# A change to a kernel

A Trainium2 kernel in raw Bass. Each change is traced through the code before it is run; then its result is given, and at the end why.

## The inputs

From the reference program:

~~~python
kernel_name = 'mk_gps_d1_gnn_r32_c95ee0'
~~~

The reference program's inputs, by name, type and shape:

~~~text
x: float32 [625, 256]
src: int32 [20000]
dst: int32 [20000]
L0_gnn_Wq: float32 [256, 256]
L0_gnn_bq: float32 [256]
L0_gnn_Wk: float32 [256, 256]
L0_gnn_bk: float32 [256]
L0_gnn_Wv: float32 [256, 256]
L0_gnn_bv: float32 [256]
L0_gnn_Wskip: float32 [256, 256]
L0_gnn_bskip: float32 [256]
L0_gnn_gamma: float32 [256]
L0_gnn_beta_ln: float32 [256]
L0_mix_w_qkv: float32 [1536, 256]
L0_mix_w_out: float32 [256, 512]
L0_mix_b_out: float32 [256]
L0_ffn_ln1_w: float32 [256]
L0_ffn_ln2_w: float32 [256]
L0_ffn_wq: float32 [256, 256]
L0_ffn_wk: float32 [128, 256]
L0_ffn_wv: float32 [128, 256]
L0_ffn_wo: float32 [256, 256]
L0_ffn_router_w: float32 [8, 256]
L0_ffn_w1: float32 [8, 682, 256]
L0_ffn_w2: float32 [8, 256, 682]
L0_ffn_w3: float32 [8, 682, 256]
~~~

## The kernel

This version passes the check below. Parts that the changes do not touch are left out, as marked.

~~~python
import numpy as np
import concourse.bass as bass
from concourse import mybir
from contextlib import ExitStack
fp32 = mybir.dt.float32
bf16 = mybir.dt.bfloat16
fp16 = mybir.dt.float16
i32 = mybir.dt.int32
u32 = mybir.dt.uint32
ALU = mybir.AluOpType
ACT = mybir.ActivationFunctionType
AX = mybir.AxisListType
N, D = 625, 256
NT, TP = 5, 125
KC = D // 128
# ... lines 16 to 19 left out
NG = ET // EG
# ... lines 21 to 23 left out
NE, HID = 8, 682
HH = HID // 2
HC = 3
# ... lines 27 to 40 stand in the diff
            return ctx.enter_context(nc.sbuf_tensor(name, shape, dt))
        def sem(name):
            return ctx.enter_context(nc.semaphore(name))
# ... lines 44 to 52 left out
        NLATE = 5
        late_flat = W13[:, NE - NLATE:NE, :, :].rearrange("p e k n -> p (e k n)")
# ... lines 55 to 57 left out
        X = late_flat[0:TP, 6624:7904].rearrange("p (i n) -> p i n", i=NT)
        cnt = late_flat[0:TP, 7904:11029].rearrange("p (i n) -> p i n", i=NT)
        edgesg = late_flat[0:NG, 7904:7904 + EG * TP].bitcast(i32)
# ... lines 61 to 68 stand in the diff
        rope = CM[0:TP, 1250:1890].rearrange("p (k i c) -> p k i c", k=2, i=NT)
        yat = CM[0:TP, 1890:2402].rearrange("p (u n) -> p u n", u=2)
# ... lines 71 to 82 stand in the diff
        QKV_MEM = sb("QKV_MEM", [128, 3140])
# ... lines 84 to 91 stand in the diff
        srcf = ER[0:TP, 160:320]
        dstrel = ER[0:TP, 320:1120].rearrange("p (b t) -> p b t", b=NT)
        dsti = ER[0:TP, 1120:1280].bitcast(i32)
        srci = ER[0:TP, 1280:1440].bitcast(i32)
        iota16 = ER[0:TP, 1440:1756].bitcast(fp16)[:, 0:N]
        xnT = sb("xnT", [128, KC, N])
# ... lines 98 to 103 stand in the diff
        bqk = sb("bqk", [128, 4])
        ln2r = sb("ln2r", [TP, D])
        ln2 = ln2r[:, :]
        cf = sb("cf", [128, 128 + 160])
# ... lines 108 to 113 stand in the diff
        identb = cbf[0:TP, 256:256 + TP]
        causal = cbf[0:TP, 384:384 + TP]
        powm = sb("powm", [TP, 80])
        st = sb("st", [TP, NT, 6])
        mv = sb("mv", [TP, NT, 2])
        v_eps = sb("v_eps", [TP, 2 * NT])
        rstd = sb("rstd", [TP, 2 * NT])
# ... lines 121 to 125 left out
        crow = sb("crow", [1, 512])
        rr = sb("rr", [1, 920])
        rangei = sb("rangei", [1, 2, NT], i32)
        mn = sb("mn", [TP, 20])
        den = sb("den", [TP, 20])
        rd = sb("rd", [TP, 4])
        mn2 = sb("mn2", [TP, 20])
# ... lines 133 to 145 stand in the diff
            sem(n) for n in ("var1", "rstd1", "xn_done", "xnT_ps", "xnT_done"))
        bq_scaled, qk_ps, qk_done, vs_ps, vs_copied, vs_done = (
            sem(n) for n in ("bq_scaled", "qk_ps", "qk_done", "vs_ps", "vs_copied", "vs_done"))
        gmm_done, gmm_ps, range_done = sem("gmm_done"), sem("gmm_ps"), sem("range_done")
# ... lines 150 to 160 left out
        h_done, hT_ps, hT_done, qkv_ps, qkr_done, vc_done, qkT_ps, qkT_done, qkr_used = (
            sem(n) for n in ("h_done", "hT_ps", "hT_done", "qkv_ps", "qkr_done", "vc_done", "qkT_ps",
                             "qkT_done", "qkr_used"))
        qkv_used = sem("qkv_used")
        S2_ps, max2_done, exp2_done, ET_ps, ET_done, AV2_done, y_done, O2_used = (
            sem(n) for n in ("S2_ps", "max2_done", "exp2_done", "ET_ps", "ET_done", "AV2_done",
                             "y_done", "O2_used"))
# ... lines 168 to 184 stand in the diff
            sp.dma_start(X, x.rearrange("(i p) c -> p i c", p=TP)).then_inc(ld_x, 16)
            sp.dma_start(cf[:, :], c_f32).then_inc(ld_const, 16)
            sp.dma_start(edgesg, edge_groups).then_inc(ld_edges, 16)
            sp.dma_start(crow[:, :], c_row).then_inc(ld_edges, 16)
# ... lines 189 to 200 left out
            sp.dma_start(rope, c_rope).then_inc(ld_const, 16)
            sp.dma_start(wqkv, w_ffn_qkv).then_inc(ld_ffn, 16)
            sp.dma_start(wo[:, :, :], w_ffn_o).then_inc(ld_ffn, 16)
            sp.dma_start(wr[:, :, :], w_router).then_inc(ld_ffn, 16)
# ... lines 205 to 215 stand in the diff
            sp.wait_ge(M2_done, 1)
            for e in range(NE):
                for j in range(2):
                    sp.dma_start(W2[:, e, HC * j:HC * j + 2, :],
                                 w2[e, HH * j:HH * j + 256, :].rearrange("(k p) d -> p k d", p=128)
# ... lines 221 to 242 stand in the diff
            def link(ins):
                steps[0] += 1
                ins.then_inc(link_pool, 1)
# ... lines 246 to 254 stand in the diff
            nc.gpsimd.tensor_scalar(bqk[:, 0:2], bqk[:, 0:2], -1.0 / 8.0, 0.0, ALU.mult, ALU.add).then_inc(bq_scaled, 1)
            pool.wait_ge(wmean_done, 1)
            wk3 = wkv.rearrange("p k (h c) -> p (k h) c", c=C)
            nc.gpsimd.tensor_tensor(wk3, wk3, wmean[:, :].unsqueeze(2).to_broadcast([128, 32, C]),
                                    ALU.subtract).then_inc(wkv_centred, 1)
# ... lines 260 to 278 left out
            for i in range(NT):
                kk = kvc[0:TP, i, 0:512].rearrange("p (h c) -> p h c", c=C)
                nc.gpsimd.tensor_tensor(kk, kk, rkv[:, i, :].unsqueeze(2).to_broadcast([TP, MH, C]),
                                        ALU.mult).then_inc(kv_normed, 1)
            mask(NT - 1)
            pool.wait_ge(varg, 1)
# ... lines 285 to 315 stand in the diff
                act.wait_ge(xnT_ps, i + 1)
                nc.scalar.copy(xnT[:, :, i * TP:(i + 1) * TP],
                               ps[:, i % 2, 0:256].rearrange("p (k n) -> p k n", k=KC)[:, :, 0:TP]).then_inc(xnT_done, 1)
            act.wait_ge(bq_scaled, 1)
            for j in range(8):
                m, (a, b) = j // 2, HALVES[j % 2]
                act.wait_ge(qk_ps, j + 1)
                nc.scalar.activation(gqkT[:, m, a:b], ps[:, 2 + j % 4, 0:b - a], ACT.Identity,
                                     bias=bqk[:, m:m + 1], scale=-0.125 if m < 2 else 1.0).then_inc(qk_done, 1)
# ... lines 325 to 393 left out
            def ffn_ET(n):
# ... lines 395 to 398 left out
                nc.scalar.copy(AT[:, n % 2, 0:i + 1, :],
                               flat(4)[0:TP, 0:640].rearrange("p (j n) -> p j n", j=NT)[:, 0:i + 1, 0:TP]).then_inc(ET_done, 1)
            def ffn_yT(i):
# ... lines 402 to 407 stand in the diff
                if n >= 3:
                    act.wait_ge(ET_ps, n - 2)
                w = TP * (i + 1)
                nc.scalar.activation(E[:, n % 3, 0:w], flat(2 * (n % 2))[0:TP, 0:w], ACT.Exp,
                                     bias=mn2[:, n:n + 1], scale=1.0,
# ... lines 413 to 430 stand in the diff
            def silu(s, j):
# ... lines 432 to 434 left out
                nc.scalar.activation(sl[:, j, :], ps[:, 2 * j, 0:HH], ACT.Silu).then_inc(silu_done, 1)
            def hT_copy(s, j):
# ... lines 437 to 443 stand in the diff
            silu(0, 1)
            with act.Fori(0, iters) as m:
# ... lines 446 to 454 left out
        def _(pe):
            def two_transposes(bank, rows, src_parts=TP):
                for k in range(KC):
                    ins = nc.tensor.transpose(ps[:, bank, 128 * k:128 * k + src_parts],
                                              rows[:, 128 * k:128 * (k + 1)], ident[0:src_parts, 0:src_parts])
                return ins
# ... lines 461 to 486 left out
            def zeros(start):
                nc.tensor.matmul(big, zero16[:, 0:128], zero16, start=start, stop=not start)
                return nc.tensor.matmul(small, zero16[:, 0:128], zero16[:, 0:N - 512], start=start, stop=not start)
# ... lines 490 to 507 left out
            def mix_kv(i):
                if i >= 2:
                    pe.wait_ge(sq_done, i - 1)
                for j in range(2):
                    for k in range(KC):
                        ins = nc.tensor.matmul(ps[0:TP, 2 + 2 * (i % 2) + j, :], xnT[:, k, i * TP:(i + 1) * TP],
# ... lines 514 to 520 stand in the diff
                    pe.wait_ge(vs_copied, i - 1)
                for k in range(KC):
# ... lines 523 to 647 left out
            def ffn_T(n):
# ... lines 649 to 654 stand in the diff
                ins.then_inc(ET_ps, 1)
# ... lines 656 to 664 left out
            def ffn_yT(i):
                pe.wait_ge(y_done, i + 1)
                if i:
                    pe.wait_ge(x2_done, i)
                two_transposes(7, yat[:, i % 2, :]).then_inc(yT_ps, 1)
            def ffn_wo(i):
                pe.wait_ge(yT_done, i + 1)
                if i:
                    pe.wait_ge(x2_done, i)
                for k in range(KC):
# ... lines 675 to 680 stand in the diff
                    pe.wait_ge(exp2_done, n - 1)
# ... lines 682 to 700 left out
                if n >= 2:
# ... lines 702 to 740 stand in the diff
                for g in range(2):
                    for k in range(KC):
# ... lines 743 to 767 left out
            pe.wait_ge(x2_done, NT)
            pe.wait_ge(ld_w, 16 * (NE - NLATE))
# ... lines 770 to 783 stand in the diff
                    e = expert(s)
# ... lines 785 to 791 stand in the diff
                    down(s - 1, e_last)
            gT(2 * iters, 0)
            down(2 * iters, expert(2 * iters))
        @block.vector
        def _(dve):
            steps = [0]
            def link(ins):
                steps[0] += 1
                ins.then_inc(link_dve, 1)
                dve.wait_ge(link_dve, steps[0])
# ... lines 802 to 855 left out
            for b in range(NT):
                first = dve.value_load(rangei[0:1, 0, b:b + 1], min_val=0, max_val=NG - 1)
                last = dve.value_load(rangei[0:1, 1, b:b + 1], min_val=1, max_val=NG)
                with dve.Fori(first, last) as gi:
                    done = dve.snap(seq, min_val=0, max_val=NT * ET)
                    r = ring[:, bass.ds(dve.snap(slot, min_val=0, max_val=SLOTS - 1), 1), :, :].rearrange("p a k n -> p (a k) n")
                    for k in range(EG):
# ... lines 863 to 865 left out
                        nc.vector.tensor_scalar(r[:, k, 640:768], iota16[:, 0:128],
                                                dstrel[:, b, bass.ds(EG * gi + k, 1)], None,
                                                ALU.is_equal).then_inc(oh_built, 1)
# ... lines 869 to 871 left out
# ... lines 872 to 878 stand in the diff
                                                  1.0 / N, None, ALU.mult)
# ... lines 880 to 884 left out
            def gnn_weigh(n):
                dve.wait_ge(exp_done, n + 1)
                nc.vector.tensor_tensor_reduce(out=E[:, n % 3, :], in0=E[:, n % 3, :], in1=cnt[:, n // 4, :], scale=1.0,
                                               scalar=0.0, op0=ALU.mult, op1=ALU.add,
                                               accum_out=den[:, n:n + 1]).then_inc(A_done, 1)
# ... lines 890 to 958 left out
            def ffn_y(i):
# ... lines 960 to 962 left out
                nc.vector.tensor_tensor(yat[:, i % 2, :].rearrange("p (h c) -> p h c", c=C),
                                        ps[0:TP, 6, 0:256].rearrange("p (h c) -> p h c", c=C),
                                        rd[:, :].unsqueeze(2).to_broadcast([TP, H, C]), ALU.mult).then_inc(y_done, 1)
                dve.wait_ge(y_done, i + 1)
                dve.sem_inc(O2_used, 1)
# ... lines 968 to 1080 stand in the diff
        return w.T.reshape(k // 128, 128, n).transpose(1, 0, 2)
# ... lines 1082 to 1090 left out
    ident = np.eye(128, dtype=np.float32)
    c_f32 = np.zeros((128, 288), np.float32)
# ... lines 1093 to 1099 stand in the diff
    c_bf[:, 0:128] = r[:, None] < r[None, :]
# ... lines 1101 to 1106 left out
    c_rope = np.stack([np.concatenate([cos, cos], 1), np.concatenate([-sin, sin], 1)])
    c_row = np.zeros((1, 512), np.float32)
# ... lines 1109 to 1115 left out
    return dict(
# ... lines 1117 to 1133 left out
        c_f32=c_f32,
        c_bf16=c_bf.astype(bf),
# ... lines 1136 to 1141 stand in the diff
    from concourse.bass_utils import run_bass_kernel_spmd as _run
# ... lines 1143 to 1149 left out
~~~

## The check

Each version is built for the chip and then run in the instruction-level simulator with its race detector on. The run must end, and the outputs must be finite and agree with the reference within bounds. A version can fail by a data race, a semaphore race, a deadlock, NaN or inf, wrong values, a read of memory that it has not written, or a refusal by the build. The simulator fills memory that was never written with NaN and refuses most reads of bytes that still belong to an earlier tile.

## Change 1, to the kernel above

~~~diff
--- before.py
+++ after.py
@@ -27,14 +27,17 @@
 HCW = (128, 128, HH - 256)
 MAXB = 17
 NB = MAXB + 1
+CAP = 640
+RW = D + 2
+XROWS = NE * CAP + 128
 EPS = 1e-5
 EPS_RMS = 1e-6
 BIG = 1e30
 def build(nc, x, edge_groups, edge_src, edge_dst, w_gnn, b_gnn_qk, b_gnn_vs, w_mix_kv, w_mix_q,
           w_mix_out, rows, w_ffn_qkv, w_ffn_o, ln1_col, w_router, w13, w2, c_f32, c_bf16, c_iota,
-          c_rope, c_row, out):
-    xg = nc.dram_tensor("xg_scratch", (NB * 128, D), fp32, kind="Internal").ap()
-    yg = nc.dram_tensor("yg_scratch", (MAXB * 128, D), fp32, kind="Internal").ap()
+          c_rope, c_row, c_pad, out):
+    xg = nc.dram_tensor("xg_scratch", (XROWS, RW), fp32, kind="Internal").ap()
+    acc = nc.dram_tensor("acc_scratch", (N + 128, D), fp32, kind="Internal").ap()
     ctx = ExitStack()
     with ctx:
         def sb(name, shape, dt=fp32):
@@ -61,8 +64,8 @@
         dbd = late_flat[:, 11029:11541].rearrange("p (e n) -> p e n", e=4)
         bvs = late_flat[0:TP, 11541:12053]
         M2 = late_flat[:, 12053:12565].rearrange("p (k n) -> p k n", k=KC)
-        zrow = late_flat[:, 12565:12821]
-        rowv = late_flat[0:TP, 12821:13589].rearrange("p (k n) -> p k n", k=3)
+        pad = late_flat[:, 12565:12565 + RW]
+        rowv = late_flat[0:TP, 12823:13591].rearrange("p (k n) -> p k n", k=3)
         gamma, beta, bout = (rowv[:, k, :] for k in range(3))
         CM = sb("CM", [128, 4352])
         AT = CM[0:TP, 0:1250].rearrange("p (u j n) -> p u j n", u=2, j=NT)
@@ -71,12 +74,11 @@
         yT = CM[:, 2402:2902].rearrange("p (u k n) -> p u k n", u=2, k=KC)
         wqkv = CM[:, 2902:3926].rearrange("p (k n) -> p k n", k=KC)
         zero16 = CM[:, 3926:4182].bitcast(fp16)
-        xblk = CM[:, 0:512].rearrange("p (u n) -> p u n", u=2)
-        xTb = CM[:, 512:1024].rearrange("p (u k n) -> p u k n", u=2, k=KC)
-        gb = CM[:, 1024:1024 + 4 * HH].rearrange("p (u j n) -> p u j n", u=2, j=2)
-        hTb = CM[:, 2390:2390 + 768].rearrange("p (j k n) -> p j k n", j=2, k=HC)
-        yb = CM[:, 3158:3158 + 512].rearrange("p (u n) -> p u n", u=2)
-        sl = CM[:, 3670:3670 + 2 * HH].rearrange("p (j n) -> p j n", j=2)
+        xblk = CM[:, 0:2 * RW].rearrange("p (u n) -> p u n", u=2)
+        xTb = CM[:, 516:1028].rearrange("p (u k n) -> p u k n", u=2, k=KC)
+        gb = CM[:, 1028:1028 + 4 * HH].rearrange("p (u j n) -> p u j n", u=2, j=2)
+        hTb = CM[:, 2392:2392 + 768].rearrange("p (j k n) -> p j k n", j=2, k=HC)
+        sl = CM[:, 3160:3160 + 2 * HH].rearrange("p (j n) -> p j n", j=2)
         NEARLY = 3
         ring = W13[:, 0:NEARLY, :, :].rearrange("p e k n -> p (e k n)")[0:TP, 0:SLOTS * EG * 384].bitcast(fp16)
         ring = ring.rearrange("p (s k n) -> p s k n", s=SLOTS, k=EG)
@@ -84,8 +86,7 @@
         QKT = QKV_MEM[:, 0:1875].rearrange("p (m n) -> p m n", m=3)
         Vc = QKV_MEM[0:TP, 1875:1875 + 640].rearrange("p (i n) -> p i n", i=NT)
         qkr = QKV_MEM[0:TP, 2515:2515 + 384]
-        Y1 = QKV_MEM[0:TP, 0:1280].rearrange("p (i n) -> p i n", i=NT)
-        Y2 = QKV_MEM[0:TP, 1280:2560].rearrange("p (i n) -> p i n", i=NT)
+        yb = QKV_MEM[:, 0:512].rearrange("p (u n) -> p u n", u=2)
         ER = sb("ER", [128, 1888])
         E = ER[0:TP, 0:1875].rearrange("p (s n) -> p s n", s=3)
         dstf = ER[0:TP, 0:160]
@@ -98,6 +99,7 @@
         xn = sb("xn", [TP, NT, D])
         x1 = sb("x1", [TP, NT, D])
         hrow = sb("hrow", [TP, NT, D])
+        rowbuf = hrow[:, :, :].rearrange("p i n -> p (i n)")[:, 0:4 * RW].rearrange("p (u k n) -> p u k n", u=2, k=2)
         wo = sb("wo", [128, KC, D])
         wr = sb("wr", [128, KC, NE])
         ln1c = sb("ln1c", [128, KC])
@@ -108,6 +110,8 @@
         ident = cf[:, 0:128]
         iota8 = cf[0:TP, 128:136]
         thr = cf[0:TP, 136:141]
+        ids = cf[0:TP, 141:146]
+        region = cf[0:TP, 146:154]
         cbf = sb("cbf", [128, 4 * 128], bf16)
         tri = cbf[0:TP, 0:TP]
         ones = cbf[0:TP, 128:128 + TP]
@@ -133,13 +137,16 @@
         den2 = sb("den2", [TP, 20])
         rt = sb("rt", [TP, 864])
         rti = sb("rti", [TP, 64], u32)
-        blki = sb("blki", [1, 32], i32)
+        blki = sb("blki", [1, 2 * NB + 4], i32)
+        slot_w = sb("slot_w", [128, 2])
+        slot_id = sb("slot_id", [128, 2], i32)
         ps = ctx.enter_context(nc.psum_tensor("ps", [128, 8, 512], fp32))
         def flat(b, n=1024):
             return ps[:, b:b + (n + 511) // 512, :].rearrange("p b n -> p (b n)")[:, 0:n]
         ld_x, ld_const, ld_edges, ld_gnn, ld_mix, ld_ffn, ld_rows = (
             sem(n) for n in ("ld_x", "ld_const", "ld_edges", "ld_gnn", "ld_mix", "ld_ffn", "ld_rows"))
-        ld_w, ld_late, xg_zeroed = sem("ld_w"), sem("ld_late"), sem("xg_zeroed")
+        ld_w, ld_late, xg_emptied = sem("ld_w"), sem("ld_late"), sem("xg_emptied")
+        ld_pad, acc_emptied, acc_stored = sem("ld_pad"), sem("acc_emptied"), sem("acc_stored")
         link_dve, link_pool = sem("link_dve"), sem("link_pool")
         consts_set = sem("consts_set")
         var1, rstd1, xn_done, xnT_ps, xnT_done = (
@@ -168,17 +175,25 @@
         yT_ps, yT_done, wo_ps, x2_done = (sem(n) for n in ("yT_ps", "yT_done", "wo_ps", "x2_done"))
         ms3, r3, flat_done, flatT_ps, flatT_done, logit_ps = (
             sem(n) for n in ("ms3", "r3", "flat_done", "flatT_ps", "flatT_done", "logit_ps"))
-        rmax_done, rexp_done, sel_done, rank_ps, blk_done, slot_done, scattered = (
-            sem(n) for n in ("rmax_done", "rexp_done", "sel_done", "rank_ps", "blk_done", "slot_done",
-                             "scattered"))
+        rmax_done, rexp_done, sel_done, rank_ps, rank_used, blk_done, slot_done = (
+            sem(n) for n in ("rmax_done", "rexp_done", "sel_done", "rank_ps", "rank_used", "blk_done",
+                             "slot_done"))
+        scattered = [sem("scattered0"), sem("scattered1")]
         xblk_ld = [sem("xblk_ld0"), sem("xblk_ld1")]
-        y_stored, last_y_stored, y_free = sem("y_stored"), sem("last_y_stored"), sem("y_free")
+        y_added, last_y_added, y_free = sem("y_added"), sem("last_y_added"), sem("y_free")
+        y_seen = sem("y_seen")
         mxT_ps, mxT_done, ab_ps, silu_done, g_done, gT_ps, gT_copied, y_ps, y_copied = (
             sem(n) for n in ("mxT_ps", "mxT_done", "ab_ps", "silu_done", "g_done", "gT_ps",
                              "gT_copied", "y_ps", "y_copied"))
-        y_gathered, out_done, out_stored = sem("y_gathered"), sem("out_done"), sem("out_stored")
+        res_done, meta_done, out_stored = sem("res_done"), sem("meta_done"), sem("out_stored")
         block = ctx.enter_context(nc.Block())
         MIX_OUT = (9, 11, 13, 15, 17)
+        FT_BANK = (5, 5, 7, 0, 2)
+        LG_BANK = (5, 5, 1, 1, 3)
+        def R(i, a, n):
+            return rt[:, 64 * (i + 1) + a:64 * (i + 1) + a + n]
+        def sel_of(i):
+            return rt[:, 840 + 4 * i:844 + 4 * i].bitcast(bf16)
         HALVES = ((0, 313), (313, 625))
         @block.sync
         def _(sp):
@@ -205,11 +220,11 @@
             sp.dma_start(ln1c[:, :], ln1_col).then_inc(ld_ffn, 16)
             for e in range(NEARLY, NE - NLATE):
                 sp.dma_start(W13[:, e, :, :], w13[:, e, :, :]).then_inc(ld_w, 16)
-            sp.wait_ge(consts_set, 3)
-            sp.dma_start(xg.rearrange("(p j) c -> p j c", p=128),
-                         zrow.unsqueeze(1).to_broadcast([128, NB, D])).then_inc(xg_zeroed, 16)
-            sp.dma_start(yg.rearrange("(p j) c -> p j c", p=128),
-                         zrow.unsqueeze(1).to_broadcast([128, MAXB, D])).then_inc(xg_zeroed, 16)
+            sp.dma_start(pad, c_pad).then_inc(ld_pad, 16)
+            sp.wait_ge(ld_pad, 16)
+            sp.dma_start(xg.rearrange("(j p) c -> p j c", p=128),
+                         pad.unsqueeze(1).to_broadcast([128, XROWS // 128, RW])).then_inc(xg_emptied, 16)
+            sp.dma_start(acc[N:N + 128, :], pad[:, 0:D]).then_inc(acc_emptied, 16)
             sp.wait_ge(cnt_ps, NT)
             for e in range(NEARLY):
                 sp.dma_start(W13[:, e, :, :], w13[:, e, :, :]).then_inc(ld_w, 16)
@@ -221,22 +236,32 @@
                                  ).then_inc(ld_late, 16)
                     sp.dma_start(W2[0:HCW[2], e, HC * j + 2, :],
                                  w2[e, HH * j + 256:HH * (j + 1), :]).then_inc(ld_late, 16)
+            sp.wait_ge(xg_emptied, 16)
+            sp.wait_ge(acc_emptied, 16)
             sp.wait_ge(var2, 1)
             for e in range(NE - NLATE, NE):
                 sp.dma_start(W13[:, e, :, :], w13[:, e, :, :]).then_inc(ld_late, 16)
-            sp.wait_ge(scattered, 16 * 2 * NT)
+            for i in range(NT):
+                sp.wait_ge(res_done, i + 1)
+                sp.dma_start(acc[i * TP:(i + 1) * TP, :], x1[:, i, :]).then_inc(acc_stored, 16)
+            def rows_of(s):
+                return sp.value_load(blki[0:1, bass.ds(s + NB, 1)], min_val=0, max_val=NE * CAP)
             sp.wait_ge(blk_done, 1)
-            iters = sp.value_load(blki[0:1, NB:NB + 1], min_val=1, max_val=(MAXB - 1) // 2)
-            sp.dma_start(xblk[:, 0, :], xg[0:128, :]).then_inc(xblk_ld[0], 16)
-            sp.dma_start(xblk[:, 1, :], xg[128:256, :]).then_inc(xblk_ld[1], 16)
+            iters = sp.value_load(blki[0:1, 2 * NB:2 * NB + 1], min_val=1, max_val=(MAXB - 1) // 2)
+            first, second = rows_of(0), rows_of(1)
+            sp.wait_ge(scattered[0], 32 * 3)
+            sp.wait_ge(scattered[1], 32 * 2)
+            sp.dma_start(xblk[:, 0, :], xg[bass.ds(first, 128), :]).then_inc(xblk_ld[0], 16)
+            sp.dma_start(xblk[:, 1, :], xg[bass.ds(second, 128), :]).then_inc(xblk_ld[1], 16)
             with sp.Fori(0, iters) as m:
                 for u, s in ((0, 2 * m + 1), (1, 2 * m + 2)):
+                    row = rows_of(s + 1)
                     sp.wait_ge(mxT_ps, s)
-                    sp.dma_start(xblk[:, u, :], xg[bass.ds(s * 128 + 128, 128), :]).then_inc(xblk_ld[u], 16)
-            for i in range(NT):
-                sp.wait_ge(out_done, i + 1)
-                sp.dma_start(out.rearrange("(i p) c -> p i c", p=TP)[:, i, :], x1[:, i, :]).then_inc(out_stored, 16)
-            sp.wait_ge(out_stored, 16 * NT)
+                    sp.wait_ge(meta_done, s)
+                    sp.dma_start(xblk[:, u, :], xg[bass.ds(row, 128), :]).then_inc(xblk_ld[u], 16)
+            sp.wait_ge(last_y_added, 16)
+            sp.dma_start(out, acc[0:N, :]).then_inc(out_stored, 16)
+            sp.wait_ge(out_stored, 16)
         @block.gpsimd
         def _(pool):
             steps = [0]
@@ -246,9 +271,8 @@
                 pool.wait_ge(link_pool, steps[0])
             nc.gpsimd.memset(powm[:, :], -0.5).then_inc(consts_set, 1)
             nc.gpsimd.memset(zero16, 0.0).then_inc(consts_set, 1)
-            nc.gpsimd.memset(zrow, 0.0).then_inc(consts_set, 1)
             nc.gpsimd.memset(dbd, 0.0).then_inc(consts_set, 1)
-            pool.wait_ge(consts_set, 4)
+            pool.wait_ge(consts_set, 3)
             pool.wait_ge(var1, 1)
             nc.gpsimd.tensor_tensor(rstd[:, 0:NT], v_eps[:, 0:NT], powm[:, 0:NT], ALU.pow).then_inc(rstd1, 1)
             pool.wait_ge(ld_gnn, 48)
@@ -285,31 +309,39 @@
             nc.gpsimd.tensor_tensor(rstd[:, 0:NT], v_eps[:, 0:NT], powm[:, 0:NT], ALU.pow).then_inc(rstdg, 1)
             pool.wait_ge(var2, 1)
             nc.gpsimd.tensor_tensor(rstd[:, :], v_eps[:, :], powm[:, 0:2 * NT], ALU.pow).then_inc(r2, 1)
-            pool.wait_ge(ms3, 1)
-            nc.gpsimd.tensor_tensor(rstd[:, 0:NT], v_eps[:, 0:NT], powm[:, 0:NT], ALU.pow).then_inc(r3, 1)
-            pool.wait_ge(slot_done, 1)
-            pool.wait_ge(xg_zeroed, 32)
-            for k in range(2):
-                for i in range(NT):
+            def scatter(i):
+                pool.wait_ge(slot_done, i + 1)
+                pool.wait_ge(xg_emptied, 16)
+                for k in range(2):
                     nc.gpsimd.indirect_dma_start(
-                        xg, bass.IndirectOffsetOnAxis(rti[:, 40 + 5 * k + i:41 + 5 * k + i], 0),
-                        hrow[:, i, :], None).then_inc(scattered, 16)
+                        xg, bass.IndirectOffsetOnAxis(rti[:, 40 + 2 * i + k:41 + 2 * i + k], 0),
+                        rowbuf[:, i % 2, k, :], None).then_inc(scattered[i % 2], 16)
+            for i in range(NT):
+                pool.wait_ge(ms3, i + 1)
+                nc.gpsimd.tensor_tensor(rstd[:, i:i + 1], v_eps[:, i:i + 1], powm[:, i:i + 1], ALU.pow).then_inc(r3, 1)
+                if i:
+                    scatter(i - 1)
+                if i < NT - 1:
+                    nc.gpsimd.tensor_tensor(x1[:, i, :], x1[:, i, :], xn[:, i, :], ALU.add).then_inc(res_done, 1)
+            scatter(NT - 1)
+            nc.gpsimd.tensor_tensor(x1[:, NT - 1, :], x1[:, NT - 1, :], xn[:, NT - 1, :], ALU.add).then_inc(res_done, 1)
             pool.wait_ge(blk_done, 1)
-            iters = pool.value_load(blki[0:1, NB:NB + 1], min_val=1, max_val=(MAXB - 1) // 2)
+            iters = pool.value_load(blki[0:1, 2 * NB:2 * NB + 1], min_val=1, max_val=(MAXB - 1) // 2)
+            pool.wait_ge(acc_stored, 16 * NT)
+            pool.wait_ge(acc_emptied, 16)
+            def add_rows(u):
+                pool.sem_inc(y_seen, 1)
+                return nc.gpsimd.indirect_dma_start(
+                    acc, bass.IndirectOffsetOnAxis(slot_id[:, u:u + 1], 0), yb[:, u, :], None,
+                    compute_op=ALU.add)
             with pool.Fori(0, iters) as m:
                 for u, s in ((0, 2 * m), (1, 2 * m + 1)):
                     pool.wait_ge(y_copied, s + 2)
-                    pool.dma_start(yg[bass.ds(s * 128, 128), :], yb[:, u, :]).then_inc(y_stored, 16)
-                    pool.wait_ge(y_stored, 16 * s + 16)
+                    add_rows(u).then_inc(y_added, 16)
+                    pool.wait_ge(y_added, 16 * s + 16)
                     pool.sem_inc(y_free, 1)
             pool.wait_ge(y_copied, 2 * iters + 2)
-            pool.dma_start(yg[bass.ds(iters * 256, 128), :], yb[:, 0, :]).then_inc(last_y_stored, 16)
-            pool.wait_ge(last_y_stored, 16)
-            for i in range(NT):
-                for k, Y in ((0, Y1), (1, Y2)):
-                    nc.gpsimd.indirect_dma_start(
-                        Y[:, i, :], None, yg,
-                        bass.IndirectOffsetOnAxis(rti[:, 40 + 5 * k + i:41 + 5 * k + i], 0)).then_inc(y_gathered, 16)
+            add_rows(0).then_inc(last_y_added, 16)
         @block.scalar
         def _(act):
             for i in range(NT):
@@ -402,6 +434,14 @@
                 act.wait_ge(yT_ps, i + 1)
                 nc.scalar.copy(yT[:, i % 2, :, :],
                                ps[:, 7, 0:256].rearrange("p (k n) -> p k n", k=KC)[:, :, 0:TP]).then_inc(yT_done, 1)
+            def flatT_copy(i):
+                act.wait_ge(flatT_ps, i + 1)
+                nc.scalar.copy(xnT[:, :, i * TP:(i + 1) * TP],
+                               ps[:, FT_BANK[i], 0:256].rearrange("p (k n) -> p k n", k=KC)[:, :, 0:TP]).then_inc(flatT_done, 1)
+            def router_exp(i):
+                act.wait_ge(rmax_done, i + 1)
+                nc.scalar.activation(R(i, 16, 8), R(i, 8, 8), ACT.Exp, bias=R(i, 52, 1),
+                                     accum_out=R(i, 53, 1)).then_inc(rexp_done, 1)
             for n in range(20):
                 i = n // 4
                 act.wait_ge(max2_done, n + 1)
@@ -413,18 +453,20 @@
                                      accum_out=den2[:, n:n + 1]).then_inc(exp2_done, 1)
                 if n >= 2:
                     ffn_ET(n - 2)
-                if n % 4 == 3 and 7 <= n < 19:
+                if n % 4 == 3 and n >= 7:
                     ffn_yT(i - 1)
+                if n % 4 == 2 and n >= 10:
+                    flatT_copy(i - 2)
+                if n % 4 == 0 and n >= 12:
+                    router_exp(i - 3)
             ffn_ET(18)
-            ffn_yT(3)
             ffn_ET(19)
-            ffn_yT(NT - 1)
-            for i in range(NT):
-                act.wait_ge(flatT_ps, i + 1)
-                nc.scalar.copy(xnT[:, :, i * TP:(i + 1) * TP],
-                               ps[:, i % 2, 0:256].rearrange("p (k n) -> p k n", k=KC)[:, :, 0:TP]).then_inc(flatT_done, 1)
-            act.wait_ge(rmax_done, 1)
-            nc.scalar.activation(rt[:, 64:104], rt[:, 64:104], ACT.Exp).then_inc(rexp_done, 1)
+            router_exp(2)
+            flatT_copy(3)
+            ffn_yT(4)
+            router_exp(3)
+            flatT_copy(4)
+            router_exp(4)
             def xT_copy(s, u):
                 act.wait_ge(mxT_ps, s + 1)
                 nc.scalar.copy(xTb[:, u, :, :], ps[:, 7, 0:256].rearrange("p (k n) -> p k n", k=KC)).then_inc(mxT_done, 1)
@@ -437,7 +479,7 @@
                 act.wait_ge(gT_ps, 2 * s + j + 1)
                 nc.scalar.copy(hTb[:, j, :, :], ps[:, 4 + j, 0:384].rearrange("p (k n) -> p k n", k=HC)).then_inc(gT_copied, 1)
             act.wait_ge(blk_done, 1)
-            iters = act.value_load(blki[0:1, NB:NB + 1], min_val=1, max_val=(MAXB - 1) // 2)
+            iters = act.value_load(blki[0:1, 2 * NB:2 * NB + 1], min_val=1, max_val=(MAXB - 1) // 2)
             xT_copy(0, 0)
             silu(0, 0)
             xT_copy(1, 1)
@@ -514,7 +556,7 @@
                                                wkv[:, k, 512 * j:512 * (j + 1)], start=(k == 0), stop=(k == KC - 1))
                 ins.then_inc(kv_ps, 1)
             pe.wait_ge(range_done, 1)
-            pe.wait_ge(consts_set, 4)
+            pe.wait_ge(consts_set, 3)
             count(0)
             for i in range(NT):
                 if i >= 2:
@@ -649,6 +691,8 @@
                 pe.wait_ge(exp2_done, n + 1)
                 if n >= 1:
                     pe.wait_ge(ET_done, n)
+                if n == 16:
+                    pe.wait_ge(rank_used, 2)
                 for j in range(n // 4 + 1):
                     ins = nc.tensor.transpose(flat(4)[0:TP, 128 * j:128 * j + TP], E[:, n % 3, TP * j:TP * (j + 1)],
                                               ident[0:TP, 0:TP])
@@ -675,6 +719,27 @@
                     ins = nc.tensor.matmul(ps[0:TP, 7, 256:512], yT[:, i % 2, k, :], wo[:, k, :],
                                            start=(k == 0), stop=(k == KC - 1))
                 ins.then_inc(wo_ps, 1)
+            def flatT(i):
+                pe.wait_ge(flat_done, i + 1)
+                two_transposes(FT_BANK[i], rowbuf[:, i % 2, 0, :]).then_inc(flatT_ps, 1)
+            def logits(i):
+                pe.wait_ge(flatT_done, i + 1)
+                if i:
+                    pe.wait_ge(rank_used, i)
+                for k in range(KC):
+                    ins = nc.tensor.matmul(ps[0:TP, LG_BANK[i], 256:256 + NE], xnT[:, k, i * TP:(i + 1) * TP],
+                                           wr[:, k, :], start=(k == 0), stop=(k == KC - 1))
+                ins.then_inc(logit_ps, 1)
+            def rank(i):
+                pe.wait_ge(sel_done, i + 1)
+                for j in range(i + 1):
+                    ins = nc.tensor.matmul(ps[0:TP, LG_BANK[i], 272:272 + NE], tri if j == i else ones, sel_of(j),
+                                           start=(j == 0), stop=(j == i))
+                if i == NT - 1:
+                    for j in range(NT):
+                        ins = nc.tensor.matmul(ps[0:TP, LG_BANK[i], 288:288 + NE], ones, sel_of(j), start=(j == 0),
+                                               stop=(j == NT - 1))
+                ins.then_inc(rank_ps, 1)
             for n in range(20):
                 i, h = n // 4, n % 4
                 if n >= 2:
@@ -702,39 +767,32 @@
                     ffn_T(n - 2)
                 if n >= 3:
                     ffn_AV(n - 3)
+                if n >= 12 and h == 0:
+                    rank(i - 3)
+                if n >= 11 and h == 3:
+                    logits(i - 2)
+                if n >= 10 and h == 2:
+                    flatT(i - 2)
+                if n >= 7 and h == 3:
+                    ffn_yT(i - 1)
                 if n >= 8 and h == 0:
-                    ffn_yT(i - 2)
-                if n >= 8 and h == 2:
                     ffn_wo(i - 2)
             ffn_T(18)
             ffn_AV(17)
+            logits(2)
+            ffn_wo(3)
             ffn_T(19)
-            ffn_yT(3)
             ffn_AV(18)
+            rank(2)
             ffn_AV(19)
-            ffn_wo(3)
+            flatT(3)
             ffn_yT(4)
+            logits(3)
             ffn_wo(4)
-            for i in range(NT):
-                pe.wait_ge(flat_done, i + 1)
-                if i >= 2:
-                    pe.wait_ge(flatT_done, i - 1)
-                two_transposes(i % 2, hrow[:, i, :]).then_inc(flatT_ps, 1)
-            for i in range(NT):
-                pe.wait_ge(flatT_done, i + 1)
-                for k in range(KC):
-                    ins = nc.tensor.matmul(ps[0:TP, 2, NE * i:NE * (i + 1)], xnT[:, k, i * TP:(i + 1) * TP], wr[:, k, :],
-                                           start=(k == 0), stop=(k == KC - 1))
-            ins.then_inc(logit_ps, 1)
-            pe.wait_ge(sel_done, 1)
-            sel = rt[:, 840:860].bitcast(bf16).rearrange("p (i e) -> p i e", i=NT)
-            for i in range(NT):
-                for j in range(i + 1):
-                    nc.tensor.matmul(ps[0:TP, 3, NE * i:NE * (i + 1)], tri if j == i else ones, sel[:, j, :],
-                                     start=(j == 0), stop=(j == i))
-            for j in range(NT):
-                ins = nc.tensor.matmul(ps[0:TP, 3, 64:64 + NE], ones, sel[:, j, :], start=(j == 0), stop=(j == NT - 1))
-            ins.then_inc(rank_ps, 1)
+            rank(3)
+            flatT(4)
+            logits(4)
+            rank(4)
             def up_gate(s, u, j, e):
                 if not isinstance(s, int):
                     pe.wait_ge(g_done, 2 * s + j - 1)
@@ -770,14 +828,14 @@
             pe.wait_ge(ld_late, 16 * (4 * NE + NLATE))
             nc.tensor.matmul(ps[:, 4, :], zero16[:, 0:128], zero16, start=True, stop=True)
             nc.tensor.matmul(ps[:, 5, :], zero16[:, 0:128], zero16, start=True, stop=True)
-            iters = pe.value_load(blki[0:1, NB:NB + 1], min_val=1, max_val=(MAXB - 1) // 2)
+            iters = pe.value_load(blki[0:1, 2 * NB:2 * NB + 1], min_val=1, max_val=(MAXB - 1) // 2)
             pe.wait_ge(xblk_ld[0], 16)
-            two_transposes(7, xblk[:, 0, :], 128).then_inc(mxT_ps, 1)
+            two_transposes(7, xblk[:, 0, 0:D], 128).then_inc(mxT_ps, 1)
             e0 = expert(0)
             pe.wait_ge(mxT_done, 1)
             up_gate(0, 0, 0, e0)
             pe.wait_ge(xblk_ld[1], 16)
-            two_transposes(7, xblk[:, 1, :], 128).then_inc(mxT_ps, 1)
+            two_transposes(7, xblk[:, 1, 0:D], 128).then_inc(mxT_ps, 1)
             up_gate(0, 0, 1, e0)
             with pe.Fori(0, iters) as m:
                 for u, s in ((1, 2 * m + 1), (0, 2 * m + 2)):
@@ -785,7 +843,7 @@
                     pe.wait_ge(mxT_done, s + 1)
                     up_gate(s, u, 0, e)
                     pe.wait_ge(xblk_ld[1 - u], 16 * m + 32)
-                    two_transposes(7, xblk[:, 1 - u, :], 128).then_inc(mxT_ps, 1)
+                    two_transposes(7, xblk[:, 1 - u, 0:D], 128).then_inc(mxT_ps, 1)
                     gT(s - 1, 1 - u)
                     up_gate(s, u, 1, e)
                     e_last = expert(s - 1)
@@ -872,7 +930,7 @@
             dve.wait_ge(cnt_done, 2 * NT)
             def mix_dbd():
                 dve.wait_ge(dots_ps, 1)
-                dve.wait_ge(consts_set, 4)
+                dve.wait_ge(consts_set, 3)
                 for r in (0, 64):
                     ins = nc.vector.tensor_scalar(dbd[r:r + 64, :, r:r + 64],
                                                   ps[r:r + 64, 7, :].rearrange("p (e n) -> p e n", e=4)[:, :, r:r + 64],
@@ -968,113 +1026,122 @@
             def ffn_x2(i):
                 dve.wait_ge(wo_ps, i + 1)
                 nc.vector.tensor_tensor(xn[:, i, :], ps[0:TP, 7, 256:512], xn[:, i, :], ALU.add).then_inc(x2_done, 1)
+                dve.wait_ge(x2_done, i + 1)
+                link(nc.vector.tensor_tensor_reduce(out=rt[:, 400:656], in0=xn[:, i, :], in1=xn[:, i, :], scale=1.0 / D,
+                                                    scalar=0.0, op0=ALU.mult, op1=ALU.add, accum_out=rt[:, 30 + i:31 + i]))
+                nc.vector.tensor_scalar(v_eps[:, i:i + 1], rt[:, 30 + i:31 + i], EPS_RMS, None, ALU.add).then_inc(ms3, 1)
+            def flat_rows(i):
+                if i >= 2:
+                    dve.wait_ge(scattered[i % 2], 32 * (i // 2))
+                dve.wait_ge(r3, i + 1)
+                for k in range(2):
+                    ins = nc.vector.scalar_tensor_tensor(out=rowbuf[:, i % 2, k, 0:D], in0=xn[:, i, :],
+                                                         scalar=rstd[:, i:i + 1], in1=ln2, op0=ALU.mult, op1=ALU.mult)
+                    if k == 0:
+                        ins.then_inc(flat_done, 1)
+                nc.vector.tensor_copy(rowbuf[:, i % 2, :, D + 1:D + 2],
+                                      ids[:, i:i + 1].unsqueeze(1).to_broadcast([TP, 2, 1]))
+            def top2(i):
+                dve.wait_ge(logit_ps, i + 1)
+                link(nc.vector.tensor_copy(R(i, 0, 8), ps[0:TP, LG_BANK[i], 256:256 + NE]))
+                link(nc.vector.max(out=R(i, 8, 8), in_=R(i, 0, 8)))
+                nc.vector.tensor_scalar(R(i, 52, 1), R(i, 8, 1), -1.0, None, ALU.mult).then_inc(rmax_done, 1)
+                link(nc.vector.max_index(out=rti[:, 8 * i:8 * i + 8], in_max=R(i, 8, 8), in_values=R(i, 0, 8)))
+                link(nc.vector.tensor_copy(R(i, 24, 2), rti[:, 8 * i:8 * i + 2]))
+                oh = R(i, 32, 16).rearrange("p (k e) -> p k e", k=2)
+                link(nc.vector.tensor_tensor(oh, iota8.unsqueeze(1).to_broadcast([TP, 2, NE]),
+                                             R(i, 24, 2).unsqueeze(2).to_broadcast([TP, 2, NE]), ALU.is_equal))
+                nc.vector.tensor_tensor(sel_of(i), oh[:, 0, :], oh[:, 1, :], ALU.add).then_inc(sel_done, 1)
+            def slots(i):
+                dve.wait_ge(rexp_done, i + 1)
+                link(nc.vector.tensor_scalar(R(i, 26, 1), R(i, 53, 1), 1e-9, 1.0, ALU.mult, ALU.add))
+                link(nc.vector.tensor_tensor(R(i, 26, 1), R(i, 26, 1), R(i, 17, 1), ALU.add))
+                link(nc.vector.reciprocal(R(i, 27, 1), R(i, 26, 1)))
+                nc.vector.tensor_copy(rowbuf[:, i % 2, 0, D:D + 1], R(i, 27, 1))
+                nc.vector.tensor_tensor(rowbuf[:, i % 2, 1, D:D + 1], R(i, 27, 1), R(i, 17, 1), ALU.mult)
+                dve.wait_ge(rank_ps, i + 1)
+                oh = R(i, 32, 16).rearrange("p (k e) -> p k e", k=2)
+                nc.vector.tensor_tensor(R(i, 54, 8), ps[0:TP, LG_BANK[i], 272:272 + NE], region, ALU.add).then_inc(rank_used, 1)
+                dve.wait_ge(rank_used, i + 1)
+                link(nc.vector.tensor_tensor(oh, oh, R(i, 54, 8).unsqueeze(1).to_broadcast([TP, 2, NE]), ALU.mult))
+                link(nc.vector.tensor_reduce(R(i, 28, 2), oh, AX.X, ALU.add))
+                nc.vector.tensor_copy(rti[:, 40 + 2 * i:42 + 2 * i], R(i, 28, 2)).then_inc(slot_done, 1)
             for n in range(20):
                 i = n // 4
                 dve.wait_ge(S2_ps, n + 1)
                 nc.vector.tensor_reduce(mn2[:, n:n + 1], flat(2 * (n % 2))[0:TP, 0:TP * (i + 1)], AX.X, ALU.max,
                                         negate=True).then_inc(max2_done, 1)
-                if n % 4 == 3 and n > 4:
+                if n % 4 == 2 and n >= 6:
                     ffn_y(i - 1)
-                if n % 4 == 3 and n >= 11:
+                if n % 4 == 0 and n >= 8:
                     ffn_x2(i - 2)
+                if n % 4 == 1 and n >= 9:
+                    flat_rows(i - 2)
+                if n % 4 == 3 and n >= 11 and n < 19:
+                    top2(i - 2)
+                if n % 4 == 0 and n >= 12:
+                    slots(i - 3)
+            top2(2)
+            ffn_x2(3)
+            slots(2)
+            flat_rows(3)
             ffn_y(4)
-            ffn_x2(3)
+            top2(3)
             ffn_x2(4)
-            dve.wait_ge(x2_done, NT)
-            for i in range(NT):
-                ins = nc.vector.tensor_tensor_reduce(out=hrow[:, i, :], in0=xn[:, i, :], in1=xn[:, i, :], scale=1.0 / D,
-                                                     scalar=0.0, op0=ALU.mult, op1=ALU.add, accum_out=rt[:, 30 + i:31 + i])
-            link(ins)
-            nc.vector.tensor_scalar(v_eps[:, 0:NT], rt[:, 30:35], EPS_RMS, None, ALU.add).then_inc(ms3, 1)
-            dve.wait_ge(r3, 1)
-            for i in range(NT):
-                nc.vector.scalar_tensor_tensor(out=hrow[:, i, :], in0=xn[:, i, :], scalar=rstd[:, i:i + 1], in1=ln2,
-                                               op0=ALU.mult, op1=ALU.mult).then_inc(flat_done, 1)
-            dve.wait_ge(logit_ps, 1)
-            dve.wait_ge(qkT_ps, NT)
-            def t3(a, n=NE):
-                return rt[:, a:a + NT * n].rearrange("p (i e) -> p i e", i=NT)
-            def bc(a):
-                return rt[:, a:a + NT].unsqueeze(2).to_broadcast([TP, NT, NE])
-            lg = ps[0:TP, 2, 0:40].rearrange("p (i e) -> p i e", i=NT)
-            link(nc.vector.tensor_reduce(rt[:, 35:40], lg, AX.X, ALU.max))
-            nc.vector.tensor_tensor(t3(64), lg, bc(35), ALU.subtract).then_inc(rmax_done, 1)
-            dve.wait_ge(rexp_done, 1)
-            link(nc.vector.tensor_reduce(rt[:, 40:45], t3(64), AX.X, ALU.add))
-            link(nc.vector.reciprocal(rt[:, 40:45], rt[:, 40:45]))
-            link(nc.vector.tensor_tensor(t3(64), t3(64), bc(40), ALU.mult))
-            for i in range(NT):
-                ins = nc.vector.max(out=rt[:, 104 + 8 * i:112 + 8 * i], in_=rt[:, 64 + 8 * i:72 + 8 * i])
-            link(ins)
-            for i in range(NT):
-                ins = nc.vector.max_index(out=rti[:, 8 * i:8 * i + 8], in_max=rt[:, 104 + 8 * i:112 + 8 * i],
-                                          in_values=rt[:, 64 + 8 * i:72 + 8 * i])
-            link(ins)
-            link(nc.vector.tensor_copy(rt[:, 144:184], rti[:, 0:40]))
-            top, idx = t3(104), t3(144)
-            io = iota8.unsqueeze(1).to_broadcast([TP, NT, NE])
-            nc.vector.tensor_tensor(t3(184), io, idx[:, :, 0:1].to_broadcast([TP, NT, NE]), ALU.is_equal)
-            link(nc.vector.tensor_tensor(t3(224), io, idx[:, :, 1:2].to_broadcast([TP, NT, NE]), ALU.is_equal))
-            nc.vector.tensor_tensor(rt[:, 840:860].bitcast(bf16).rearrange("p (i e) -> p i e", i=NT), t3(184), t3(224),
-                                    ALU.add).then_inc(sel_done, 1)
-            link(nc.vector.tensor_tensor(rt[:, 45:50], top[:, :, 0], top[:, :, 1], ALU.add))
-            link(nc.vector.tensor_scalar(rt[:, 45:50], rt[:, 45:50], 1e-9, None, ALU.add))
-            link(nc.vector.reciprocal(rt[:, 45:50], rt[:, 45:50]))
-            nc.vector.tensor_tensor(rt[:, 50:55], top[:, :, 0], rt[:, 45:50], ALU.mult)
-            nc.vector.tensor_tensor(rt[:, 55:60], top[:, :, 1], rt[:, 45:50], ALU.mult)
-            dve.wait_ge(rank_ps, 1)
-            tot = ps[0:TP, 3, 64:72]
-            link(nc.vector.tensor_tensor(rt[:, 264:304].rearrange("p (e k) -> p e k", e=NE),
-                                         tot.unsqueeze(2).to_broadcast([TP, NE, 5]),
-                                         thr.unsqueeze(1).to_broadcast([TP, NE, 5]), ALU.is_gt))
-            link(nc.vector.tensor_reduce(rt[:, 304:312], rt[:, 264:304].rearrange("p (e k) -> p e k", e=NE), AX.X, ALU.add))
-            link(nc.vector.tensor_tensor_scan(rt[:, 312:320], cf[0:TP, 160:168], rt[:, 304:312], 0.0,
-                                              ALU.mult, ALU.add))
-            link(nc.vector.tensor_tensor(rt[:, 320:328], rt[:, 312:320], rt[:, 304:312], ALU.subtract))
-            link(nc.vector.tensor_scalar(rt[:, 320:328], rt[:, 320:328], 128.0, None, ALU.mult))
-            link(nc.vector.tensor_tensor(t3(328), ps[0:TP, 3, 0:40].rearrange("p (i e) -> p i e", i=NT),
-                                         rt[:, 320:328].unsqueeze(1).to_broadcast([TP, NT, NE]), ALU.add))
-            nc.vector.tensor_tensor(t3(184), t3(184), t3(328), ALU.mult)
-            link(nc.vector.tensor_tensor(t3(224), t3(224), t3(328), ALU.mult))
-            nc.vector.tensor_reduce(rt[:, 370:375], t3(184), AX.X, ALU.add)
-            link(nc.vector.tensor_reduce(rt[:, 375:380], t3(224), AX.X, ALU.add))
-            nc.vector.tensor_copy(rti[:, 40:50], rt[:, 370:380]).then_inc(slot_done, 1)
+            slots(3)
+            flat_rows(4)
+            top2(4)
+            slots(4)
+            tot = ps[0:1, LG_BANK[NT - 1], 288:288 + NE]
+            blks, upto = rr[:, 700:708], rr[:, 708:716]
+            link(nc.vector.tensor_tensor(rr[:, 640:680].rearrange("p (e k) -> p e k", e=NE),
+                                         tot.unsqueeze(2).to_broadcast([1, NE, 5]),
+                                         thr[0:1, :].unsqueeze(1).to_broadcast([1, NE, 5]), ALU.is_gt))
+            link(nc.vector.tensor_reduce(blks, rr[:, 640:680].rearrange("p (e k) -> p e k", e=NE), AX.X, ALU.add))
+            link(nc.vector.tensor_tensor_scan(upto, cf[0:1, 160:168], blks, 0.0, ALU.mult, ALU.add))
             e_of = rr[:, 720:720 + NB * NE].rearrange("p (g e) -> p g e", g=NB)
-            link(nc.vector.tensor_tensor(e_of, rt[0:1, 312:320].unsqueeze(1).to_broadcast([1, NB, NE]),
+            e_blk = rr[:, 0:NB * NE].rearrange("p (g e) -> p g e", g=NB)
+            link(nc.vector.tensor_tensor(e_of, upto.unsqueeze(1).to_broadcast([1, NB, NE]),
                                          crow[:, 480:480 + NB].unsqueeze(2).to_broadcast([1, NB, NE]), ALU.is_le))
-            link(nc.vector.tensor_reduce(rr[:, 880:880 + NB], e_of, AX.X, ALU.add))
-            link(nc.vector.tensor_scalar(rr[:, 880:880 + NB], rr[:, 880:880 + NB], float(NE - 1), None, ALU.min))
-            link(nc.vector.tensor_tensor(rr[:, 910:918], rt[0:1, 319:320].to_broadcast([1, 8]), crow[:, 500:508], ALU.is_gt))
-            link(nc.vector.tensor_reduce(rr[:, 880 + NB:881 + NB], rr[:, 910:918], AX.X, ALU.add))
-            nc.vector.tensor_copy(blki[:, 0:NB + 1], rr[:, 880:881 + NB]).then_inc(blk_done, 1)
+            nc.vector.tensor_tensor(rr[:, 600:608], upto[:, 7:8].to_broadcast([1, 8]), crow[:, 500:508], ALU.is_gt)
+            link(nc.vector.tensor_tensor(e_blk, e_of, blks.unsqueeze(1).to_broadcast([1, NB, NE]), ALU.mult))
+            nc.vector.tensor_reduce(rr[:, 200:200 + NB], e_of, AX.X, ALU.add)
+            nc.vector.tensor_reduce(rr[:, 236:237], rr[:, 600:608], AX.X, ALU.add)
+            link(nc.vector.tensor_reduce(rr[:, 240:240 + NB], e_blk, AX.X, ALU.add))
+            link(nc.vector.tensor_tensor(rr[:, 240:240 + NB], crow[:, 480:480 + NB], rr[:, 240:240 + NB], ALU.subtract))
+            link(nc.vector.tensor_scalar(rr[:, 240:240 + NB], rr[:, 240:240 + NB], 128.0, None, ALU.mult))
+            link(nc.vector.scalar_tensor_tensor(out=rr[:, 218:218 + NB], in0=rr[:, 200:200 + NB], scalar=float(CAP),
+                                                in1=rr[:, 240:240 + NB], op0=ALU.mult, op1=ALU.add))
+            nc.vector.tensor_scalar(rr[:, 200:200 + NB], rr[:, 200:200 + NB], float(NE - 1), None, ALU.min)
+            link(nc.vector.tensor_scalar(rr[:, 218:218 + NB], rr[:, 218:218 + NB], float(NE * CAP), None, ALU.min))
+            nc.vector.tensor_copy(blki[:, 0:2 * NB + 1], rr[:, 200:201 + 2 * NB]).then_inc(blk_done, 1)
             dve.wait_ge(blk_done, 1)
             def gate(s, u, j):
                 dve.wait_ge(silu_done, 2 * s + j + 1)
                 nc.vector.tensor_tensor(gb[:, u, j, :], ps[:, 2 * j + 1, 0:HH], sl[:, j, :], ALU.mult).then_inc(g_done, 1)
-            iters = dve.value_load(blki[0:1, NB:NB + 1], min_val=1, max_val=(MAXB - 1) // 2)
+            iters = dve.value_load(blki[0:1, 2 * NB:2 * NB + 1], min_val=1, max_val=(MAXB - 1) // 2)
             dve.sem_inc(y_copied, 1)
             dve.sem_inc(y_free, 2)
             def y_copy(s, u):
                 dve.wait_ge(y_ps, s + 1)
                 dve.wait_ge(y_free, s + 1)
-                nc.vector.tensor_copy(yb[:, u, :], ps[:, 6, 0:D]).then_inc(y_copied, 1)
+                nc.vector.tensor_scalar(yb[:, u, :], ps[:, 6, 0:D], slot_w[:, u:u + 1], None,
+                                        ALU.mult).then_inc(y_copied, 1)
+            def meta(u, s):
+                dve.wait_ge(y_free, s + 1)
+                dve.wait_ge(xblk_ld[u], s // 2 * 16 + 16 if isinstance(s, int) else 16 * m + 16 + 16 * (1 - u))
+                nc.vector.tensor_copy(slot_w[:, u:u + 1], xblk[:, u, D:D + 1])
+                nc.vector.tensor_copy(slot_id[:, u:u + 1], xblk[:, u, D + 1:D + 2]).then_inc(meta_done, 1)
             gate(0, 0, 0)
             gate(0, 0, 1)
+            meta(0, 0)
             with dve.Fori(0, iters) as m:
                 for u, s in ((1, 2 * m + 1), (0, 2 * m + 2)):
                     gate(s, u, 0)
                     gate(s, u, 1)
+                    meta(u, s)
                     y_copy(s - 1, 1 - u)
             y_copy(2 * iters, 0)
-            for i in range(NT):
-                ins = nc.vector.tensor_tensor(x1[:, i, :], x1[:, i, :], xn[:, i, :], ALU.add)
-            link(ins)
-            for i in range(NT):
-                dve.wait_ge(y_gathered, 16 * 2 * NT)
-                link(nc.vector.scalar_tensor_tensor(out=x1[:, i, :], in0=Y1[:, i, :], scalar=rt[:, 50 + i:51 + i],
-                                                    in1=x1[:, i, :], op0=ALU.mult, op1=ALU.add))
-                nc.vector.scalar_tensor_tensor(out=x1[:, i, :], in0=Y2[:, i, :], scalar=rt[:, 55 + i:56 + i],
-                                               in1=x1[:, i, :], op0=ALU.mult, op1=ALU.add).then_inc(out_done, 1)
 def laid_out(a):
     def cols(w):
         n, k = w.shape
@@ -1093,7 +1160,11 @@
     c_f32[:, 0:128] = ident
     c_f32[:, 128:136] = np.arange(8)
     c_f32[:, 136:141] = np.arange(5) * 128
+    c_f32[:, 141:146] = np.arange(128)[:, None] + TP * np.arange(NT)
+    c_f32[:, 146:154] = CAP * np.arange(NE)
     c_f32[:, 160:168] = 1.0
+    c_pad = np.zeros((128, RW), np.float32)
+    c_pad[:, D + 1] = N + np.arange(128)
     bf = mybir.dt.np(bf16)
     r = np.arange(128)
     c_bf = np.zeros((128, 512), np.float32)
@@ -1136,6 +1207,7 @@
         c_iota=np.arange(N).astype(np.float16),
         c_rope=c_rope.reshape(2, NT, TP, C).transpose(2, 0, 1, 3).astype(np.float32),
         c_row=c_row,
+        c_pad=c_pad,
     )
 def kernel(**inputs):
     import concourse.bacc as _bacc
~~~

### Trace

1. The hunks, in order.
   - Constants: `CAP=640`, `RW=258`, `XROWS=8*640+128=5248`. DRAM `xg` is widened to RW columns; `acc` (753 rows) replaces `yg`.
   - Late area: `zrow` becomes `pad` (258 wide), and `rowv` shifts by 2.
   - CM views: `xblk`, `xTb`, `gb`, `hTb`, `sl` are re-offset. `yb` moves to QKV_MEM; `Y1` and `Y2` go.
   - `rowbuf` is carved from `hrow`. `ids` and `region` come from `cf`. `blki` grows; `slot_w` and `slot_id` are new.
   - Semaphores: `rank_used`, `scattered[2]`, `y_added`, `y_seen`, `res_done`, `meta_done`, `ld_pad`, `acc_*`. Tables `FT_BANK=(5,5,7,0,2)` and `LG_BANK=(5,5,1,1,3)`.
   - SP: pad fill, acc store, block loads at row offsets, final DRAM copy.
   - Pool: `consts_set` falls to 3; per-tile r3, scatter and residual; accumulating scatter of results.
   - ACT: `flatT_copy` and `router_exp` enter the n loop.
   - PE: `flatT`, `logits` and `rank` per tile, in the loop and the tail.
   - DVE: per-tile x2, rows, top2 and slots; block table; `meta`.
   - Host: `c_pad`, `ids`, `region`.

2. Sizes. CM: `xblk` 0..516, `xTb` 516..1028, `gb` 1028..2392, `hTb` 2392..3160, `sl` 3160..3842. They tile without overlap, inside 4352. `rowbuf` takes 4*258=1032 of 1280 words. `blki` has 40 words and 37 are written. These close.

3. Does removing a memset leave a wait short? Three increments of `consts_set` remain (powm, zero16, dbd), and the waits read 3. Closed by `pool.wait_ge(consts_set, 3)` and its two fellows.

4. Block table. Is a row index ever past `xg`? `e_blk` sums the blocks of finished experts, so row = 640*e + 128*(g - prefix), clipped to 5120 by `float(NE * CAP)`. 5120+128 = 5248 = XROWS. `rows_of(s + 1)` reaches block 17 at iters=8, word 35; iters is word 36. An expert holds at most 625 rows, under 640. Unused rows carry id N+p from `c_pad`, distinct within a block because 640 is a multiple of 128. Thus the accumulating DMA names no row twice: tokens occur once per expert. This closes.

5. Loop metadata. Is `slot_id[u]` rewritten while the DMA of block s-2 reads it? `meta(u, s)` waits `y_free >= s+1`; `y_free` starts at 2 and is 2+(s-1)=s+1 only after block s-2 has landed. Is `xblk[u]` reloaded before `meta` read it? SP's load of block s+1 waits `meta_done >= s`, the count given by block s-1, the prior user of that buffer. Both close. `meta` on u=1, m=0 waits 16; on u=0 it waits 32; these match the loads.

6. Accumulates into `acc`: consecutive ones can touch the same token rows. `pool.wait_ge(y_added, 16 * s + 16)` holds each until the earlier one is complete, as the Trainium skill's DMA page asks of accumulating DMAs. The last goes after the loop's last wait. Initial rows are guarded by `acc_stored >= 80`. Closed.

7. Pool and DVE around the scatter. Can they block each other? `flat_rows(2)` needs `scattered[0] >= 32`, that is scatter(0), issued at pool i=1 after `ms3 >= 2`. `ffn_x2(1)` and `slots(0)` both come at DVE n=12, before n=17. For tile 4, `scattered[0] >= 64` needs scatter(2) at pool i=3, after `ms3 >= 4`; `ffn_x2(3)` and `slots(2)` precede. No cycle.

8. Call counts per tile, loop against tail.
   - ACT `flatT_copy`: n=10,14,18 give 0,1,2; tail 3,4. `router_exp`: n=12,16 give 0,1; tail 2,3,4. `ffn_yT`: n=7,11,15,19 give 0..3; tail 4.
   - DVE `flat_rows`: 9,13,17 give 0,1,2; tail 3,4. `top2`: `n >= 11 and n < 19` gives n=11,15, tiles 0,1; tail 2,3,4. `slots`: 12,16 give 0,1; tail 2,3,4.
   - PE `flatT`: 10,14,18 give 0,1,2; tail 3,4. `rank`: 12,16 give 0,1; tail 2,3,4. `ffn_wo`: 8,12,16 give 0,1,2; tail 3,4.
   - PE `logits`: `if n >= 11 and h == 3:` holds at n=11, 15 and also 19, giving tiles 0,1,2. The tail then calls `logits(2)`, `logits(3)`, `logits(4)`.

   So tile 2 is computed twice, and `logit_ps` receives six increments for five tiles. DVE's condition has the bound `n < 19`; PE's has none.

9. What does the second `logits(2)` do? The first, at n=19, writes `ps[0:TP, 1, 256:264]` and raises `logit_ps` to 3. On DVE, after the n=19 maximum, `top2(2)` waits `logit_ps >= 3` and copies those eight columns of bank 1 out. The second, in the tail, comes after `ffn_T(18)` and `ffn_AV(17)`, and its printed waits are `flatT_done >= 3` and `rank_used >= 2`. `rank_used` 2 is raised by `slots(1)` at DVE n=16, well before `top2(2)`. `ffn_T(18)` adds `exp2_done >= 19` and `ET_done >= 18`, which are ACT's and do not depend on `top2(2)`. The body of `ffn_AV` is left out, but its printed order places it on heads up to 17, and `ffn_y(4)` lies after `top2(2)` on DVE. Nothing shown orders PE's rewrite of bank 1 against DVE's read of it.

   The Trainium skill's PSUM page says that a TensorE write and a VectorE read in one bank and quadrant must be kept apart by semaphores, because the hardware does not arbitrate.

10. Does the second write at least put back the same values? It does, from the same `xnT` and `wr`, but with `start` at k=0 the half sum is exposed meanwhile. That does not remove the hazard.

11. The shifted count goes further. The duplicate brings `logit_ps` to 4, so `top2(3)`, waiting for 4, passes without the real `logits(3)`. It reads `LG_BANK[3]` = bank 1, the same columns, still holding tile 2's logits. `logits(3)` on PE waits `flatT_done >= 4` and `rank_used >= 3` (from `slots(2)`, earlier than `top2(3)`), so that write is unordered with the read too. Tile 3 would route by tile 2's logits. `top2(4)` waits for 5, which the true `logits(3)` meets, and reads bank 3 before `logits(4)` has written it. Finite wrong routing follows if the run goes on.

12. Would it hang instead? `rank(i)` waits `sel_done`, which `top2` raises early rather than late. `logits(4)` needs `rank_used >= 4` from `slots(3)`, whose `rank_ps >= 4` comes from `rank(3)` before it. No wait is starved.

13. Bank use of the first `logits(2)`: S2(18) covers flat(0) to column 625, so bank 1 columns 0..112. `flatT_copy(2)` stands after exp(18) on ACT, so `flatT_done >= 3` orders it. That one closes.

14. Weighing. The extra `logits(2)` at n=19 leaves PE writes to bank 1 unordered with `top2(2)` and `top2(3)` on every schedule, and the detector should meet that before any output is compared. Wrong routing is the second consequence, ranked behind it. The forecast is a data race in PSUM bank 1 between TensorE and VectorE.

Verdict before the run: it fails with a data race (chance of passing: 4 in 100).

### Result

The version failed with a data race.

~~~text
PsumBankConflict: PSUM bank conflict (core 0): DVE READ(ps) and the earlier PE WRITE(ps) both use PSUM bank 1, partitions 0-31, and nothing orders them: the earlier instruction is PE instruction #942 and engine DVE is only synchronized with PE instructions through #929.
Prior Instruction I-2516 :  PE Matmult wait:S[rank_used]>=2 out=[dt.float32@ps_set+768:[[4096, 125], [1, 8]]] in=[dt.float32@wr_set:[[16, 128], [1, 8]], dt.float32@xnT_set+250:[[1250, 128], [1, 125]]] start_tensor_calc=True stop_tensor_calc=False tile_size=(128, 128) tile_position=(0, 0) 
Current Instruction I-4457 : DVE TensorCopy wait:S[logit_ps]>=3 out=[dt.float32@rt_set+192:[[864, 125], [1, 8]]] in=[dt.float32@ps_set+768:[[4096, 125], [1, 8]]]  update:S[link_dve]++1
~~~

## Trying a fix

Steps 8 and 9 found it: PE #942, the Matmult waiting `rank_used` >= 2, is likely the tail's second `logits(2)`; DVE's `TensorCopy` waiting `logit_ps` >= 3 is `top2(2)`. The loop call stays, because its `flatT_done` wait precedes `ffn_yT(3)` in bank 7; the tail call goes.

~~~diff
--- before.py
+++ after.py
@@ -780,5 +780,4 @@
             ffn_T(18)
             ffn_AV(17)
-            logits(2)
             ffn_wo(3)
             ffn_T(19)
~~~

`logits` now runs five times, so `logit_ps` counts match `top2`, and bank 1 is next written by `rank(2)`, after `sel_done` >= 3. The removed waits, `flatT_done` >= 3 and `rank_used` >= 2, already stand in the loop call, so no order is lost. The remaining risk is a fault hidden later, in the block loop, its metadata or the accumulating DMAs; their printed counts close, so a pass is likely. Chance of passing: 87 in 100.

The patched version passed the check.

The run confirms that five `logits` calls and the loop's own waits satisfy the check through to the outputs; the patched version was not run on a chip. The patch cures the fault: the rewrite of bank 1 and the extra `logit_ps` increment are both gone. It gives up nothing of the change and adds no wait. Dropping the loop call instead would need `flatT_done` >= 3 again before `ffn_yT(3)`.

## Why change 1 failed

The rule comes from the message and from the Trainium skill's PSUM page: accesses by two engines to one bank and quadrant need an order. Before the change, one batch of `logits` matmuls wrote bank 2 once for all tiles and raised `logit_ps` once. DVE waited for that one increment, and PE did not write those columns again until after `sel_done`, which DVE raised after its reads of them.

A chip could be harmed too: the PSUM page says the hardware does not arbitrate an overlap, and the extra increment releases `top2(3)` and `top2(4)` one call early.

The trace in hindsight. The forecast before the run was right. Step 8 decided it by counting the `logits` calls, and step 9 named the pair that the message reports. Steps 8 and 9 hold. Step 14 places the extra call at n=19, but the write that is unordered with `top2(2)` is the tail call's, as step 9 has it; the write at n=19 is the one that `logit_ps` >= 3 orders before the read.

The result settles step 9's doubt about the hidden `ffn_AV`: nothing in it orders the second write against the read. Step 11's second fault, `logit_ps` running one ahead for `top2(3)` and `top2(4)`, was not reached by the failing run. The patched version does not have it, since five calls now give five increments. The code supports step 11: `flatT(4)`, which `logits(4)` needs, itself waits for `flat_rows(4)`, the call directly before `top2(4)`.

To carry over. When per-tile work is moved partly into a software-pipelined loop and partly into its tail, list the tiles each engine's conditions produce and check that every producer runs once per tile, as its consumer's semaphore count assumes. When a duplicate call is dropped, check which later PSUM write relied on its waits.
